# CIN and MLP kernel: later loading of the final-sum and MLP weights, and reordering of the Scalar engine's per-tile tail work

A Trainium2 kernel in raw Bass, reviewed for correctness before it was run.

## The reference

~~~python
import numpy as np
import jax
import jax.numpy as jnp
def _softmax(x, axis=-1):
    return jax.nn.softmax(x, axis=axis)
def _gelu(x):
    return jax.nn.gelu(x, approximate=True)
def _silu(x):
    return jax.nn.silu(x)
def _sigmoid(x):
    return jax.nn.sigmoid(x)
def _layernorm(x, axis=-1, eps=1e-05):
    m = jnp.mean(x, axis=axis, keepdims=True)
    v = jnp.var(x, axis=axis, keepdims=True)
    return (x - m) / jnp.sqrt(v + eps)
def _scatter_add(tgt, idx, src, axis=0):
    return tgt.at[idx].add(src)
def _segment_sum(src, seg, n):
    return jax.ops.segment_sum(src, seg, n)
kernel_name = 'mk_dlrm_tower_d1_rec_r8_571653'
def setup_inputs(seed: int=0):
    np.random.seed(seed)
    _w = jnp.asarray
    def _rec_inputs():
        import jax
        import jax.numpy as jnp
        _tk = jax.random.key(seed)
        dense_ctx = jax.random.normal(jax.random.fold_in(_tk, 190), (2048, 16), jnp.float32)
        ids = jnp.stack([jax.random.randint(jax.random.fold_in(_tk, 200 + f), (2048,), 0, v, jnp.int32) for f, v in enumerate([1000, 125000, 12500, 1250, 1000, 1250, 125000, 125000, 1250, 1250, 1000, 125000, 1250, 1000, 125000, 125000, 1000, 125000, 1250, 12500, 1250, 1250, 1250, 12500, 12500, 1250, 1000, 1250, 1000, 1000, 12500, 1250, 12500, 1250, 1000, 1000, 1000, 1250, 1250])], axis=1)
        tbl_0 = 0.05 * jax.random.normal(jax.random.fold_in(_tk, 500 + 0), (1000, 32), jnp.float32)
        tbl_1 = 0.05 * jax.random.normal(jax.random.fold_in(_tk, 500 + 1), (125000, 32), jnp.float32)
        tbl_2 = 0.05 * jax.random.normal(jax.random.fold_in(_tk, 500 + 2), (12500, 32), jnp.float32)
        tbl_3 = 0.05 * jax.random.normal(jax.random.fold_in(_tk, 500 + 3), (1250, 32), jnp.float32)
        tbl_4 = 0.05 * jax.random.normal(jax.random.fold_in(_tk, 500 + 4), (1000, 32), jnp.float32)
        tbl_5 = 0.05 * jax.random.normal(jax.random.fold_in(_tk, 500 + 5), (1250, 32), jnp.float32)
        tbl_6 = 0.05 * jax.random.normal(jax.random.fold_in(_tk, 500 + 6), (125000, 32), jnp.float32)
        tbl_7 = 0.05 * jax.random.normal(jax.random.fold_in(_tk, 500 + 7), (125000, 32), jnp.float32)
        tbl_8 = 0.05 * jax.random.normal(jax.random.fold_in(_tk, 500 + 8), (1250, 32), jnp.float32)
        tbl_9 = 0.05 * jax.random.normal(jax.random.fold_in(_tk, 500 + 9), (1250, 32), jnp.float32)
        tbl_10 = 0.05 * jax.random.normal(jax.random.fold_in(_tk, 500 + 10), (1000, 32), jnp.float32)
        tbl_11 = 0.05 * jax.random.normal(jax.random.fold_in(_tk, 500 + 11), (125000, 32), jnp.float32)
        tbl_12 = 0.05 * jax.random.normal(jax.random.fold_in(_tk, 500 + 12), (1250, 32), jnp.float32)
        tbl_13 = 0.05 * jax.random.normal(jax.random.fold_in(_tk, 500 + 13), (1000, 32), jnp.float32)
        tbl_14 = 0.05 * jax.random.normal(jax.random.fold_in(_tk, 500 + 14), (125000, 32), jnp.float32)
        tbl_15 = 0.05 * jax.random.normal(jax.random.fold_in(_tk, 500 + 15), (125000, 32), jnp.float32)
        tbl_16 = 0.05 * jax.random.normal(jax.random.fold_in(_tk, 500 + 16), (1000, 32), jnp.float32)
        tbl_17 = 0.05 * jax.random.normal(jax.random.fold_in(_tk, 500 + 17), (125000, 32), jnp.float32)
        tbl_18 = 0.05 * jax.random.normal(jax.random.fold_in(_tk, 500 + 18), (1250, 32), jnp.float32)
        tbl_19 = 0.05 * jax.random.normal(jax.random.fold_in(_tk, 500 + 19), (12500, 32), jnp.float32)
        tbl_20 = 0.05 * jax.random.normal(jax.random.fold_in(_tk, 500 + 20), (1250, 32), jnp.float32)
        tbl_21 = 0.05 * jax.random.normal(jax.random.fold_in(_tk, 500 + 21), (1250, 32), jnp.float32)
        tbl_22 = 0.05 * jax.random.normal(jax.random.fold_in(_tk, 500 + 22), (1250, 32), jnp.float32)
        tbl_23 = 0.05 * jax.random.normal(jax.random.fold_in(_tk, 500 + 23), (12500, 32), jnp.float32)
        tbl_24 = 0.05 * jax.random.normal(jax.random.fold_in(_tk, 500 + 24), (12500, 32), jnp.float32)
        tbl_25 = 0.05 * jax.random.normal(jax.random.fold_in(_tk, 500 + 25), (1250, 32), jnp.float32)
        tbl_26 = 0.05 * jax.random.normal(jax.random.fold_in(_tk, 500 + 26), (1000, 32), jnp.float32)
        tbl_27 = 0.05 * jax.random.normal(jax.random.fold_in(_tk, 500 + 27), (1250, 32), jnp.float32)
        tbl_28 = 0.05 * jax.random.normal(jax.random.fold_in(_tk, 500 + 28), (1000, 32), jnp.float32)
        tbl_29 = 0.05 * jax.random.normal(jax.random.fold_in(_tk, 500 + 29), (1000, 32), jnp.float32)
        tbl_30 = 0.05 * jax.random.normal(jax.random.fold_in(_tk, 500 + 30), (12500, 32), jnp.float32)
        tbl_31 = 0.05 * jax.random.normal(jax.random.fold_in(_tk, 500 + 31), (1250, 32), jnp.float32)
        tbl_32 = 0.05 * jax.random.normal(jax.random.fold_in(_tk, 500 + 32), (12500, 32), jnp.float32)
        tbl_33 = 0.05 * jax.random.normal(jax.random.fold_in(_tk, 500 + 33), (1250, 32), jnp.float32)
        tbl_34 = 0.05 * jax.random.normal(jax.random.fold_in(_tk, 500 + 34), (1000, 32), jnp.float32)
        tbl_35 = 0.05 * jax.random.normal(jax.random.fold_in(_tk, 500 + 35), (1000, 32), jnp.float32)
        tbl_36 = 0.05 * jax.random.normal(jax.random.fold_in(_tk, 500 + 36), (1000, 32), jnp.float32)
        tbl_37 = 0.05 * jax.random.normal(jax.random.fold_in(_tk, 500 + 37), (1250, 32), jnp.float32)
        tbl_38 = 0.05 * jax.random.normal(jax.random.fold_in(_tk, 500 + 38), (1250, 32), jnp.float32)
        _rk = jax.random.fold_in(_tk, 7)
        W_top1 = 0.0693375 * jax.random.normal(jax.random.fold_in(_tk, 801), (208, 512), jnp.float32)
        W_top2 = 0.0441942 * jax.random.normal(jax.random.fold_in(_tk, 802), (512, 256), jnp.float32)
        W_top3 = 0.0625 * jax.random.normal(jax.random.fold_in(_tk, 803), (256, 1), jnp.float32)
        b_top1 = jnp.zeros((512,), jnp.float32)
        b_top2 = jnp.zeros((256,), jnp.float32)
        return (dense_ctx, ids, tbl_0, tbl_1, tbl_2, tbl_3, tbl_4, tbl_5, tbl_6, tbl_7, tbl_8, tbl_9, tbl_10, tbl_11, tbl_12, tbl_13, tbl_14, tbl_15, tbl_16, tbl_17, tbl_18, tbl_19, tbl_20, tbl_21, tbl_22, tbl_23, tbl_24, tbl_25, tbl_26, tbl_27, tbl_28, tbl_29, tbl_30, tbl_31, tbl_32, tbl_33, tbl_34, tbl_35, tbl_36, tbl_37, tbl_38, W_top1, b_top1, W_top2, b_top2, W_top3)
    dense_ctx, ids, tbl_0, tbl_1, tbl_2, tbl_3, tbl_4, tbl_5, tbl_6, tbl_7, tbl_8, tbl_9, tbl_10, tbl_11, tbl_12, tbl_13, tbl_14, tbl_15, tbl_16, tbl_17, tbl_18, tbl_19, tbl_20, tbl_21, tbl_22, tbl_23, tbl_24, tbl_25, tbl_26, tbl_27, tbl_28, tbl_29, tbl_30, tbl_31, tbl_32, tbl_33, tbl_34, tbl_35, tbl_36, tbl_37, tbl_38, W_top1, b_top1, W_top2, b_top2, W_top3 = _rec_inputs()
    def _L0_rec_setup():
        import jax, jax.numpy as jnp
        import numpy as np
        LAYER_SIZES = (128, 128)
        def _cin_layer(h0, h, W):
            F0, Fi = (h0.shape[1], h.shape[1])
            K = W.shape[1]
            Wr = W.reshape(F0, Fi, K)
            return jnp.einsum('bid,bjd,ijk->bkd', h0, h, Wr)
        key = jax.random.key(seed)
        k1, k2, k3 = jax.random.split(key, 3)
        B, F0, D = (256, 39, 32)
        F1 = LAYER_SIZES[0] // 2
        x = jax.random.normal(k1, (B, F0, D), dtype=jnp.float32)
        W1 = jax.random.normal(k2, (F0 * F0, LAYER_SIZES[0]), dtype=jnp.float32) * 0.05
        W2 = jax.random.normal(k3, (F0 * F1, LAYER_SIZES[1]), dtype=jnp.float32) * 0.05
        return {'x': x, 'W1': W1, 'W2': W2}
    _L0_rec_all = _L0_rec_setup()
    _L0_rec_in = {k: v for k, v in _L0_rec_all.items() if k in ('W1', 'W2')}
    del _L0_rec_all
    return {'dense_ctx': dense_ctx, 'ids': ids, 'tbl_0': tbl_0, 'tbl_1': tbl_1, 'tbl_2': tbl_2, 'tbl_3': tbl_3, 'tbl_4': tbl_4, 'tbl_5': tbl_5, 'tbl_6': tbl_6, 'tbl_7': tbl_7, 'tbl_8': tbl_8, 'tbl_9': tbl_9, 'tbl_10': tbl_10, 'tbl_11': tbl_11, 'tbl_12': tbl_12, 'tbl_13': tbl_13, 'tbl_14': tbl_14, 'tbl_15': tbl_15, 'tbl_16': tbl_16, 'tbl_17': tbl_17, 'tbl_18': tbl_18, 'tbl_19': tbl_19, 'tbl_20': tbl_20, 'tbl_21': tbl_21, 'tbl_22': tbl_22, 'tbl_23': tbl_23, 'tbl_24': tbl_24, 'tbl_25': tbl_25, 'tbl_26': tbl_26, 'tbl_27': tbl_27, 'tbl_28': tbl_28, 'tbl_29': tbl_29, 'tbl_30': tbl_30, 'tbl_31': tbl_31, 'tbl_32': tbl_32, 'tbl_33': tbl_33, 'tbl_34': tbl_34, 'tbl_35': tbl_35, 'tbl_36': tbl_36, 'tbl_37': tbl_37, 'tbl_38': tbl_38, 'W_top1': W_top1, 'b_top1': b_top1, 'W_top2': W_top2, 'b_top2': b_top2, 'W_top3': W_top3, 'L0_rec_W1': _L0_rec_in['W1'], 'L0_rec_W2': _L0_rec_in['W2']}
def reference(dense_ctx, ids, tbl_0, tbl_1, tbl_2, tbl_3, tbl_4, tbl_5, tbl_6, tbl_7, tbl_8, tbl_9, tbl_10, tbl_11, tbl_12, tbl_13, tbl_14, tbl_15, tbl_16, tbl_17, tbl_18, tbl_19, tbl_20, tbl_21, tbl_22, tbl_23, tbl_24, tbl_25, tbl_26, tbl_27, tbl_28, tbl_29, tbl_30, tbl_31, tbl_32, tbl_33, tbl_34, tbl_35, tbl_36, tbl_37, tbl_38, W_top1, b_top1, W_top2, b_top2, W_top3, L0_rec_W1, L0_rec_W2):
    import jax
    import jax.numpy as jnp
    def _L0_rec_ref(x, W1, W2):
        import jax, jax.numpy as jnp
        import numpy as np
        LAYER_SIZES = (128, 128)
        def _cin_layer(h0, h, W):
            F0, Fi = (h0.shape[1], h.shape[1])
            K = W.shape[1]
            Wr = W.reshape(F0, Fi, K)
            return jnp.einsum('bid,bjd,ijk->bkd', h0, h, Wr)
        conv1 = _cin_layer(x, x, W1)
        half = LAYER_SIZES[0] // 2
        hidden1 = conv1[:, :half, :]
        final1 = conv1[:, half:, :]
        conv2 = _cin_layer(x, hidden1, W2)
        final = jnp.concatenate([final1, conv2], axis=1)
        return jnp.sum(final, axis=2)
    e = jnp.stack([tbl_0[ids[:, 0]], tbl_1[ids[:, 1]], tbl_2[ids[:, 2]], tbl_3[ids[:, 3]], tbl_4[ids[:, 4]], tbl_5[ids[:, 5]], tbl_6[ids[:, 6]], tbl_7[ids[:, 7]], tbl_8[ids[:, 8]], tbl_9[ids[:, 9]], tbl_10[ids[:, 10]], tbl_11[ids[:, 11]], tbl_12[ids[:, 12]], tbl_13[ids[:, 13]], tbl_14[ids[:, 14]], tbl_15[ids[:, 15]], tbl_16[ids[:, 16]], tbl_17[ids[:, 17]], tbl_18[ids[:, 18]], tbl_19[ids[:, 19]], tbl_20[ids[:, 20]], tbl_21[ids[:, 21]], tbl_22[ids[:, 22]], tbl_23[ids[:, 23]], tbl_24[ids[:, 24]], tbl_25[ids[:, 25]], tbl_26[ids[:, 26]], tbl_27[ids[:, 27]], tbl_28[ids[:, 28]], tbl_29[ids[:, 29]], tbl_30[ids[:, 30]], tbl_31[ids[:, 31]], tbl_32[ids[:, 32]], tbl_33[ids[:, 33]], tbl_34[ids[:, 34]], tbl_35[ids[:, 35]], tbl_36[ids[:, 36]], tbl_37[ids[:, 37]], tbl_38[ids[:, 38]]], axis=1)
    z = _L0_rec_ref(e, L0_rec_W1, L0_rec_W2)
    z = z.reshape(z.shape[0], -1)
    h = jnp.concatenate([z, dense_ctx], axis=1)
    h = jnp.maximum(h @ W_top1 + b_top1, 0.0)
    h = jnp.maximum(h @ W_top2 + b_top2, 0.0)
    y = h @ W_top3
    return y
_drawn_inputs = setup_inputs
def setup_inputs(seed=0):
    import zlib
    import numpy as np
    out = dict(_drawn_inputs(seed))
    spreads = {'b_top1': (0.0, 0.1), 'b_top2': (0.0, 0.1)}
    factors = {'tbl_0': 4.712,
     'tbl_1': 4.87,
     'tbl_2': 4.895,
     'tbl_3': 4.989,
     'tbl_4': 4.789,
     'tbl_5': 4.584,
     'tbl_6': 4.783,
     'tbl_7': 4.625,
     'tbl_8': 4.775,
     'tbl_9': 4.826,
     'tbl_10': 5.116,
     'tbl_11': 4.365,
     'tbl_12': 4.837,
     'tbl_13': 4.696,
     'tbl_14': 4.264,
     'tbl_15': 4.746,
     'tbl_16': 4.533,
     'tbl_17': 4.611,
     'tbl_18': 4.885,
     'tbl_19': 5.092,
     'tbl_20': 4.918,
     'tbl_21': 4.802,
     'tbl_22': 5.061,
     'tbl_23': 5.1,
     'tbl_24': 4.599,
     'tbl_25': 4.741,
     'tbl_26': 4.828,
     'tbl_27': 4.611,
     'tbl_28': 4.565,
     'tbl_29': 4.762,
     'tbl_30': 4.243,
     'tbl_31': 4.621,
     'tbl_32': 4.955,
     'tbl_33': 4.468,
     'tbl_34': 5.022,
     'tbl_35': 4.807,
     'tbl_36': 4.967,
     'tbl_37': 4.706,
     'tbl_38': 4.645,
     'L0_rec_W2': 5.653}
    for name, (base, spread) in spreads.items():
        noise = np.random.default_rng([zlib.crc32(name.encode()), seed]).standard_normal(out[name].shape)
        drawn = base * np.exp(spread * noise) if base else spread * noise
        out[name] = jnp.asarray(drawn.astype(out[name].dtype))
    for name, factor in factors.items():
        out[name] = (out[name] * factor).astype(out[name].dtype)
    return out
~~~

## The kernel before

This version passed the check below.

Parts that the change does not touch are left out, as marked.

~~~python
from contextlib import ExitStack
import concourse.bass as bass
from concourse import mybir
F32 = mybir.dt.float32
BF16 = mybir.dt.bfloat16
I16 = mybir.dt.int16
I32 = mybir.dt.int32
ALU = mybir.AluOpType
ACT = mybir.ActivationFunctionType
P = 128
F = 39
D = 32
Q = 4
HID = 64
HALF_HID = HID // 2
FIN1 = 64
CONV2 = 128
B = 2048
TILES = B // P
CHUNKS = 2 * TILES
PAIRS = TILES // 2
PLACES = 32
HALF = PLACES // 2
SAMPLES = HALF * Q
SLICE = HALF * D
COLS = Q * SLICE
THIRDS = 3
ROWS = THIRDS * F
PRODUCTS = [(0, 4), (0, 1), (0, 2), (1, 2), (0, 3), (1, 3), (2, 3)]
STEPS = len(PRODUCTS)
LAST = STEPS - 1
W1T = -(-F * F // P)
W1LAST = F * F - (W1T - 1) * P
FH = -(-F // 2)
SLOT = 32
TOP = F - SLOT
# ... lines 37 to 39 left out
GS = HID + F
GM = 2 * F
GROUPS = [3, 3, 2]
SPREAD = 2 * sum(GROUPS[:2])
DENSE = 16
PARTS = [slice(0, 19), slice(19, 32), slice(32, F)]
HOT = [26, 28, 29, 34, 35, 36]
N_HOT = len(HOT)
HOT_ROWS = 1000
HOT_P = 125
HOT_C = HOT_ROWS // HOT_P
HOT_TILES = TILES - 1
HOT_IDS = HOT_TILES * P
N_FIRST = 3
BANK_TILES = 5
HOT_BANKS = HOT_TILES // BANK_TILES
HOT_PLACE = [0, 1, 0, 1, 2, 1][:N_HOT]
HOT_DONE = [N_HOT - HOT_PLACE[::-1].index(u) for u in range(2)]
T1 = 512
T2 = 256
ROTATION = [(0, 0, 0), (1, 2, 5), (4, 10, 12), (15, 19, 18)]
LEFT, = set(range(1, F // 2 + 1)) - {min((ROTATION[v][g] - ROTATION[u][g]) % F, (ROTATION[u][g] - ROTATION[v][g]) % F)
                                     for u, v in PRODUCTS if v < 4 for g in range(THIRDS)}
ROTATION.append((0, LEFT))
COPIES = len(ROTATION)
AGAIN = max(r for rs in ROTATION for r in rs)
XROWS = F + AGAIN
BANKS = 2
PAIR = [(0, 2), (1, 3)]
RING = 4
AHEAD = 3
NEMB = 2
COPY_USES = [[t for t, uv in enumerate(PRODUCTS) if u in uv] for u in range(COPIES)]
LOAD_ORDER = sorted(range(COPIES), key=lambda u: COPY_USES[u][0])
def hot_ids_of(n):
    return B if n < N_FIRST else HOT_IDS
def since(count, first):
    return count >= first
def build(nc, dense, ids, hot_ids, hot_rows, tables, W_top1, b_top1, W_top2, b_top2, W_top3, W1, W2,
          fold_c, to_columns_c, to_samples_c, xt, hot_t, y_out):
    with ExitStack() as ctx:
        def sb(name, shape, dt):
            return ctx.enter_context(nc.sbuf_tensor(name, shape, dt))
        def sem(name):
            return ctx.enter_context(nc.semaphore(name))
# ... lines 85 to 144 left out
        hidden = ctx.enter_context(nc.psum_tensor("hidden", [P, 2, BANKS, 512], F32))
        sums = ctx.enter_context(nc.psum_tensor("sums", [P, 4, 512], F32))
# ... lines 147 to 170 left out
        w1_loaded = sem("w1_loaded")
        fin_loaded = sem("fin_loaded")
        fin_weights = sem("fin_weights")
        mlp_loaded = sem("mlp_loaded")
        zeroed = sem("zeroed")
        w1_split = sem("w1_split")
        w_folded = sem("w_folded")
# ... lines 178 to 182 left out
        spilled = [sem(f"spilled{u}") for u in range(2)]
        copied = [[sem(f"copied{u}_{s}") for s in range(len(x_copy[u]))] for u in range(COPIES)]
        multiplied = sem("multiplied")
        hid_pairs = sem("hid_pairs")
# ... lines 187 to 212 left out
        SPILLS = 2 * (len(PARTS) + 1)
        N_GROUPS = len(GROUPS)
        PAIRS_A_CHUNK = STEPS * BANKS
        def pairs_done(chunk, t, bank):
            return PAIRS_A_CHUNK * chunk + BANKS * t + bank + 1
        def gram_places(k, chunk, j):
            n = GROUPS[j] * Q
            col = k % 2 * HALF * Q + 2 * sum(GROUPS[:j]) * Q + k // 2 * P
            group = hidden[:, j] if chunk == CHUNKS - 1 and j < 2 else gram
            return slice(col, col + 2 * n), group[:, :, 0:n * F].rearrange("p u (b i) -> p i u b", i=F)
        def gathers(tile, s):
            part = PARTS[s]
            each = len([f for f in range(part.start, part.stop) if f not in HOT])
            first = len([f for f in range(part.start, part.stop) if f not in HOT[:N_FIRST]])
            return each * (tile // 2 + 1) + (first - each if tile % 2 == 0 else 0)
        def loads_done(u, tile, k):
            return 16 * len(ROTATION[u]) * (tile + 1 if len(x_copy[u]) == 2 else 2 * tile + k + 1)
        @block.sync
        def _(sp):
            sp.dma_start(ids_tile[0][:, :], ids_t[0]).then_inc(ids_loaded[0], 16)
            sp.dma_start(hot_in, hot_ids.rearrange("n (t p) -> (n t) p", p=P)).then_inc(hot_in_loaded, 16)
            sp.wait_ge(zeroed, 1)
            sp.wait_ge(hot_cast, 1)
            sp.dma_start(hot_t.rearrange("n (t p) -> (n t) p", p=P), hot_narrow).then_inc(hot_stored, 16)
            sp.wait_ge(hot_stored, 16)
            for n in range(N_HOT):
                sp.dma_start(hot_index[n], hot_t[n, B - hot_ids_of(n):].partition_broadcast(HOT_P)).then_inc(hot_index_loaded[n], 16)
                if n == 0:
                    w1_hid = W1[0:(W1T - 1) * P, 0:HID].rearrange("(t p) k -> p t k", p=P)
                    sp.dma_start(w1_in[:, 0:W1T - 1, :], w1_hid).then_inc(w1_loaded, 16)
                    sp.dma_start(w1_in[0:W1LAST, W1T - 1, :], W1[(W1T - 1) * P:F * F, 0:HID]).then_inc(w1_loaded, 16)
            sp.dma_start(ids_tile[1][:, :], ids_t[1]).then_inc(ids_loaded[1], 16)
            sp.wait_ge(zeroed, 4)
            sp.dma_start(w_fin2[:, 0:FH - 1, :],
                         W2[0:(FH - 1) * P, :].rearrange("(h p) n -> p h n", p=P)).then_inc(fin_loaded, 16)
            sp.dma_start(w_fin2[0:HID, FH - 1, :], W2[(FH - 1) * P:F * HID, :]).then_inc(fin_loaded, 16)
            w1_fin = W1[:, HID:HID + FIN1].rearrange("(i j) k -> j i k", j=F)
            for c in range(4):
                rows = slice(c * SLOT, (c + 1) * SLOT)
                top = slice(c * SLOT, c * SLOT + TOP)
                n = len(range(c, F, 4))
                n_top = len(range(c, TOP, 4))
                sp.dma_start(w_fin1[rows, 0:n, :], w1_fin[0:SLOT, c::4, :]).then_inc(fin_loaded, 16)
                sp.dma_start(w_fin1[top, F1A:F1A + n_top, :],
                             w1_fin[SLOT:F, SLOT + c::4, :]).then_inc(fin_loaded, 16)
                sp.dma_start(w_swapped[rows, 0:n_top, :],
                             w1_fin[SLOT + c::4, 0:SLOT, :].rearrange("i j k -> j i k")).then_inc(fin_loaded, 16)
            with nc.allow_non_contiguous_dma(reason="a few hundred words"):
                sp.dma_start(wt3[:, :], W_top3.rearrange("(m p) n -> p (m n)", p=P)).then_inc(mlp_loaded, 16)
                sp.dma_start(bias1[:, :], b_top1.rearrange("(m p) -> p m", p=P)).then_inc(mlp_loaded, 16)
                sp.dma_start(bias2[:, :], b_top2.rearrange("(m p) -> p m", p=P)).then_inc(mlp_loaded, 16)
            sp.dma_start(wt1a[:, :], W_top1[FIN1:FIN1 + CONV2, :]).then_inc(mlp_loaded, 16)
            sp.dma_start(wt1b[0:FIN1, :], W_top1[0:FIN1, :]).then_inc(mlp_loaded, 16)
            sp.dma_start(wt1b[FIN1:FIN1 + DENSE, :],
                         W_top1[FIN1 + CONV2:FIN1 + CONV2 + DENSE, :]).then_inc(mlp_loaded, 16)
            sp.dma_start(wt2[:, :, :], W_top2.rearrange("(m p) n -> p m n", p=P)).then_inc(mlp_loaded, 16)
            def spill(p, u):
                tile = 2 * p + u
                if since(tile, 2):
                    for v in range(COPIES):
                        for k in range(2):
                            if k or len(x_copy[v]) == 2:
                                sp.wait_ge(copied[v][k % len(x_copy[v])], loads_done(v, tile - 2, k))
                for s, part in enumerate(PARTS):
                    sp.wait_ge(gathered[u][s], 16 * gathers(tile, s))
                    if s == 1:
                        if tile:
                            sp.wait_ge(placed, tile)
                        else:
                            sp.wait_ge(first_placed, N_FIRST)
                    runs = [(part.start, part.stop, part.start)]
                    if s == 0:
                        runs.append((0, AGAIN, F))
                    for first, end, row in runs:
                        for h in range(2):
                            sp.dma_start(
                                xt[u, row:row + end - first, h, :].rearrange("f (s d) -> s f d", d=D),
                                emb[u][h::2, first * D:end * D].rearrange("s (f d) -> s f d", d=D),
                            ).then_inc(spilled[u], 16)
            def load_copies(p, u, k):
                chunk = 4 * p + 2 * u + k
                if k == 0:
                    sp.wait_ge(spilled[u], 16 * SPILLS * (p + 1))
                for v in LOAD_ORDER:
                    ahead = len(x_copy[v])
                    if since(chunk, ahead):
                        sp.wait_ge(multiplied, pairs_done(chunk - ahead, COPY_USES[v][-1], BANKS - 1))
                    elif v == 4:
                        sp.wait_ge(cleared, 3)
                    else:
                        sp.wait_ge(hot_summed, HOT_DONE[chunk])
                    for g, r in enumerate(ROTATION[v]):
                        sp.dma_start(x_copy[v][k % ahead][g::THIRDS, :],
                                     xt[u, r:r + F, k, :]).then_inc(copied[v][k % ahead], 16)
            def next_ids(p, u):
                sp.wait_ge(gathered[u][len(PARTS) - 1], 16 * gathers(2 * p + u, len(PARTS) - 1))
                sp.dma_start(ids_tile[u][:, :], ids_t[bass.ds(2 * p + 2 + u, 1)].rearrange("o p f -> (o p) f")
                             ).then_inc(ids_loaded[u], 16)
            def pair_body(p, last_pair):
                for u in range(2):
                    spill(p, u)
                    if not last_pair:
                        next_ids(p, u)
                    for k in range(2):
                        load_copies(p, u, k)
            pair_body(0, False)
            for p in range(1, PAIRS - 1):
                pair_body(p, False)
            pair_body(PAIRS - 1, True)
            sp.wait_ge(y_ready, 1)
            sp.dma_start(y_out.rearrange("(t p) c -> t (p c)", p=P), y_row[:, :]).then_inc(stored, 16)
            sp.wait_ge(stored, 16)
        @block.gpsimd
        def _(pool):
            def look_up(u, first=False):
                for f in range(F):
                    if f in (HOT[:N_FIRST] if first else HOT):
                        continue
                    s = [part.start <= f < part.stop for part in PARTS].index(True)
                    pool.indirect_dma_start(
                        out=emb[u][:, f * D:(f + 1) * D], out_offset=None, in_=tables[f],
                        in_offset=bass.IndirectOffsetOnAxis(ap=ids_tile[u][:, f:f + 1], axis=0),
                    ).then_inc(gathered[u][s], 16)
            for u in range(2):
                pool.wait_ge(ids_loaded[u], 16)
                look_up(u, u == 0)
            for p in range(PAIRS - 1):
                for u in range(2):
                    pool.wait_ge(ids_loaded[u], 16 * (p + 2))
                    pool.wait_ge(xt_ready, 2 * p + u + 1)
                    pool.wait_ge(spilled[u], 16 * SPILLS * (p + 1))
                    look_up(u)
        @block.tensor
        def _(pe):
            def hidden_step(k, chunk, t):
                if t == 0 and since(chunk, 2):
                    pe.wait_ge(hid_turned, 2 * chunk - 2)
                for bank in range(BANKS):
                    pe.wait_ge(multiplied, pairs_done(chunk, t, bank))
                    for c in range(2):
                        at = 2 * ((PAIRS_A_CHUNK * k + BANKS * t + bank) % RING) + c
                        mm = nc.tensor.matmul(hidden[64 * c:64 * c + 64, k % 2, bank, :],
                                              w_pairs[0:ROWS, t, bank * HALF_HID:bank * HALF_HID + HID],
                                              blocks[0:ROWS, at, :], start=(t == 0), stop=(t == LAST))
                    mm.then_inc(hid_pairs, 1)
            def gram_group(k, chunk, j):
# ... lines 359 to 363 left out
                into = gram
                if chunk == CHUNKS - 1 and j < 2:
                    into = hidden[:, j]
                elif chunk == CHUNKS - 1:
# ... lines 368 to 370 left out
                for r in range(2 * GROUPS[j]):
                    place = 2 * sum(GROUPS[:j]) + r
                    for half in range(2):
                        rows = slice(64 * half, 64 * half + 64)
                        mm = nc.tensor.matmul(into[0:GS, half, r * GM:(r + 1) * GM],
                                              gst[k // 2][rows, 2 * place + k % 2, 0:GS],
                                              xdiag[rows, place, :], start=True, stop=True)
                mm.then_inc(gram_filled, 1)
            def final_sums(tile, u, j):
                if j == 0:
# ... lines 381 to 383 left out
                    if since(tile, 1):
                        pe.wait_ge(fin_out, 3 * tile)
                        pe.wait_ge(l2_act, tile)
                cols = slice(u * P, (u + 1) * P)
                n_all = FH + F1
                for n in range(n_all * j // 3, n_all * (j + 1) // 3):
                    if n < FH:
                        mm = nc.tensor.matmul(fin_conv2, w_fin2[:, n, :], gram2[:, n, cols],
                                              start=(n == 0), stop=(n == FH - 1))
                    else:
                        h = n - FH
# ... lines 395 to 463 left out
            pe.wait_ge(w_ready, 2)
            def pair_body(p, first):
                for k in range(4):
                    chunk = 4 * p + k
                    for t in range(STEPS):
                        hidden_step(k, chunk, t)
                        if t in (2, 4, 6):
# ... lines 471 to 475 left out
                            if k == 3:
                                if first and j == 0:
                                    pe.wait_ge(fin_weights, 1)
                                final_sums(2 * p, 0, j)
                        if not first:
# ... lines 481 to 487 left out
            pair_body(0, True)
            pe.wait_ge(mlp_loaded, 16 * 7)
            for p in range(1, PAIRS):
                pair_body(p, False)
# ... lines 492 to 501 left out
            pe.wait_ge(y_copied, TILES)
            nc.tensor.matmul(fin[0:TILES, 0:P], y_col[:, :], to_samples[:, :], start=True, stop=True).then_inc(y_turned, 1)
        @block.scalar
        def _(act):
            def sort_hidden(k, chunk):
                if since(chunk, 1):
                    act.wait_ge(hid_turned, 2 * chunk - 1)
                for bank in range(BANKS):
                    act.wait_ge(hid_pairs, pairs_done(chunk, LAST, bank))
                    for c in range(2):
                        q, other = 2 * c + bank, 2 * c + 1 - bank
# ... lines 513 to 516 left out
                for q in (1, 3):
                    rows = slice(32 * q, 32 * q + 32)
                    op = nc.scalar.activation(hidden[rows, k % 2, 0, :], hidden[rows, k % 2, 1, :], ACT.Copy)
                op.then_inc(hid_sorted, 1)
            def place(tile):
                rows = emb[tile % 2][:, :].rearrange("p (f d) -> p f d", d=D)
                for n in range(N_HOT):
                    if n and HOT[n] == HOT[n - 1] + 1:
                        continue
                    end = next(m for m in range(n + 1, N_HOT + 1) if m == N_HOT or HOT[m] != HOT[n] + m - n)
                    op = nc.scalar.activation(rows[:, HOT[n]:HOT[n] + end - n, :], looked_up[:, tile - 1, n:end, :], ACT.Copy)
                op.then_inc(placed, 1)
            def spread_x(k, tile, chunk, part):
                places = slice(0, SPREAD) if part == 0 else slice(SPREAD, HALF)
                if part == 0 and k % 2 == 0:
                    act.wait_ge(xt_ready, tile + 1)
                    if tile + 2 < TILES:
# ... lines 534 to 537 left out
                for q in range(Q):
                    rows = slice(32 * q, 32 * q + 32)
                    op = nc.scalar.activation(
                        xdiag[rows, places, q % 2 * F:(q % 2 + 1) * F],
                        gst[k // 2][rows, 2 * places.start + k % 2:2 * places.stop:2, HID:GS], ACT.Copy)
                op.then_inc(xdiag_ready, 1)
            def gram_copy(k, tile, chunk, j):
                act.wait_ge(gram_filled, N_GROUPS * chunk + j + 1)
                if k % 2 == 0 and j == 0 and since(tile, 2):
                    act.wait_ge(fin_done, tile - 1)
                cols, g = gram_places(k, chunk, j)
                def copy(out, i, rows, last_copy=False):
                    op = nc.scalar.activation(out[:, :, cols].rearrange("p h (u b) -> p h u b", u=2), g[rows, i], ACT.Copy)
                    if last_copy:
                        op.then_inc(gram_out, 1)
                if chunk < CHUNKS - 1:
                    copy(gram2[0:HID, :], slice(0, F, 2), slice(0, HID))
                    copy(gram2[HID:P, 0:FH - 1], slice(1, F, 2), slice(0, HID))
                for c in range(4):
                    rows = slice(c * SLOT, (c + 1) * SLOT)
                    copy(gram1[rows, 0:len(range(c, F, 4))], slice(c, F, 4), slice(HID, HID + SLOT))
                    rows = slice(c * SLOT, c * SLOT + TOP)
                    copy(gram1[rows, F1A:F1A + len(range(c, TOP, 4))], slice(SLOT + c, F, 4),
                         slice(HID + SLOT, GS), last_copy=(c == 3))
            def fin_half_copy(tile):
                act.wait_ge(fin_done, tile + 1)
                nc.scalar.activation(fin_half[:, :], fin_final1[64:128, :], ACT.Copy).then_inc(fin_half_out, 1)
            def relu1(tile):
                act.wait_ge(l1_done, tile + 1)
                for m in range(T1 // P):
                    op = nc.scalar.activation(act1[:, m, :], outs1[:, m, :], ACT.Relu, bias=bias1[:, m:m + 1])
                op.then_inc(l1_act, 1)
            def relu2(tile):
                act.wait_ge(l2_done, tile + 1)
                for m in range(T2 // P):
                    op = nc.scalar.activation(act2[:, m, :], outs2[:, m, :], ACT.Relu, bias=bias2[:, m:m + 1])
                op.then_inc(l2_act, 1)
            def pair_body(p, first):
                for k in range(4):
                    chunk, tile, done = 4 * p + k, 2 * p + k // 2, 2 * p - 2 + k // 2
                    for t in range(STEPS):
                        if k % 2 == 0 and not first:
                            if t == 0:
                                fin_half_copy(done)
                            if t == 5:
                                relu1(done)
                        if t == LAST:
                            sort_hidden(k, chunk)
                            if chunk == CHUNKS - 1:
                                fin_half_copy(TILES - 2)
                        if t in (2, 4, 6) and (k or not first):
                            gram_copy((k - 1) % 4, 2 * p + (k - 1) // 2, chunk - 1, t // 2 - 1)
                        if t in (4, 6):
                            spread_x(k, tile, chunk, t // 2 - 2)
                        if k % 2 == 0 and not first and t == LAST:
                            relu2(done)
            act.dma_start(row_number[:, :], hot_rows).then_inc(hot_loaded, 16)
            for n, f in enumerate(HOT):
                act.dma_start(hot_table[:, 0, n * HOT_C * D:(n + 1) * HOT_C * D],
                              tables[f].rearrange("(p c) d -> p (c d)", c=HOT_C)).then_inc(hot_loaded, 16)
            act.dma_start(to_columns[:, :], to_columns_c).then_inc(consts_loaded, 16)
            act.dma_start(to_samples[:, :], to_samples_c).then_inc(consts_loaded, 16)
            act.dma_start(dense_in, dense.rearrange("(t p) c -> p t c", p=P)).then_inc(consts_loaded, 16)
            act.wait_ge(hot_index_loaded[1], 16)
            act.dma_start(fold, fold_c).then_inc(fold_loaded, 16)
            act.wait_ge(dense_turned, 1)
            for c in range(4):
                op = nc.scalar.activation(
                    dense_rows[32 * c:32 * c + DENSE, :, :].rearrange("p (a b) n -> p a b n", a=2),
                    hidden[0:DENSE, :, :, c * P:(c + 1) * P], ACT.Copy)
            op.then_inc(dense_ready, 1)
            for n in range(N_HOT):
                act.wait_ge(hot_summed, n + 1)
                if n < N_FIRST:
                    nc.scalar.activation(emb[0][:, HOT[n] * D:(HOT[n] + 1) * D], first_rows(n), ACT.Copy).then_inc(first_placed, 1)
                if n:
                    act.wait_ge(hot_ready, n)
# ... lines 615 to 617 left out
            act.wait_ge(cleared, 3)
            pair_body(0, True)
            act.wait_ge(mlp_loaded, 16 * 7)
            for p in range(1, PAIRS):
                pair_body(p, False)
            gram_copy(3, TILES - 1, CHUNKS - 1, 0)
            gram_copy(3, TILES - 1, CHUNKS - 1, 1)
            relu1(TILES - 2)
            gram_copy(3, TILES - 1, CHUNKS - 1, 2)
            relu2(TILES - 2)
            fin_half_copy(TILES - 1)
            relu1(TILES - 1)
            relu2(TILES - 1)
        @block.vector
        def _(dve):
            def turn_x(p, u):
                tile = 2 * p + u
                for s, part in enumerate(PARTS):
                    dve.wait_ge(gathered[u][s], 16 * gathers(tile, s))
                if tile:
                    dve.wait_ge(placed, tile)
                else:
                    dve.wait_ge(first_placed, N_FIRST)
                if since(tile, 2):
                    dve.wait_ge(gram_filled, 2 * N_GROUPS * (tile - 1))
                nc.vector.transpose(gst[u][:, :, HID:GS].rearrange("p r f -> p f r"),
                                    emb[u][:, :].rearrange("p (f d) -> p f d", d=D)).then_inc(xt_ready, 1)
            def two_slices(tile, bank):
                return tile[:, :].rearrange("p (c b n) -> p c b n", c=2, b=BANKS)[:, :, bank, :]
            def multiply(p, k, t):
                chunk = 4 * p + k
                u, v = PRODUCTS[t]
                for w in (u, v):
                    if COPY_USES[w][0] == t:
                        dve.wait_ge(copied[w][k % len(x_copy[w])], loads_done(w, 2 * p + k // 2, k % 2))
                for bank in range(BANKS):
                    n = PAIRS_A_CHUNK * k + BANKS * t + bank
                    if since(chunk, 1) or n >= RING:
                        dve.wait_ge(hid_pairs, pairs_done(chunk, t, bank) - RING)
                    at = 2 * (n % RING)
                    a, b = x_copy[u][k % len(x_copy[u])], x_copy[v][k % len(x_copy[v])]
                    if chunk >= CHUNKS - 2:
                        op = nc.vector.tensor_tensor(blocks[0:ROWS, at:at + 2, :], two_slices(a, bank),
# ... lines 661 to 666 left out
            def copy_gram2(j):
                dve.wait_ge(gram_filled, N_GROUPS * (CHUNKS - 1) + j + 1)
                cols, g = gram_places(3, CHUNKS - 1, j)
                nc.vector.tensor_copy(gram2[0:HID, :, cols].rearrange("p h (u b) -> p h u b", u=2), g[0:HID, 0:F:2])
                nc.vector.tensor_copy(gram2[HID:P, 0:FH - 1, cols].rearrange("p h (u b) -> p h u b", u=2),
                                      g[0:HID, 1:F:2]).then_inc(gram2_out, 1)
            def turn_hidden(k, chunk):
                for high in (1, 0):
                    dve.wait_ge(hid_sorted, 2 * chunk + 2 - high)
                    if high and since(chunk, 4):
                        dve.wait_ge(gram_filled, N_GROUPS * (chunk - 3))
                    source = hid_high[:, :] if high else hidden[:, k % 2, 0, :]
                    nc.vector.transpose(gst[k // 2][:, k % 2::2, high * HALF_HID:high * HALF_HID + HALF_HID],
                                        source.rearrange("p (r d) -> p r d", d=D)).then_inc(hid_turned, 1)
            def final_copy(tile):
                dve.wait_ge(fin_half_out, tile + 1)
                nc.vector.tensor_tensor(z_rest[0:FIN1, :], fin_final1[0:FIN1, :], fin_half[:, :],
                                        ALU.add).then_inc(fin_out, 1)
                nc.vector.tensor_scalar(z_conv2[:, :], fin_conv2, 1.0, None, ALU.mult).then_inc(fin_out, 1)
                at = tile % 4 * 32
                nc.vector.tensor_scalar(z_rest[FIN1:FIN1 + DENSE, :], dense_rows[at:at + DENSE, tile // 4, :],
                                        1.0, None, ALU.mult).then_inc(fin_out, 1)
            def y_copy(tile):
                dve.wait_ge(y_done, tile + 1)
                nc.vector.tensor_scalar(y_col[:, bass.ds(tile, 1)], misc[:, 0:1], 1.0, None,
                                        ALU.mult).then_inc(y_copied, 1)
            nc.vector.memset(w1_in[96:P, W1T - 1, :], 0.0).then_inc(zeroed, 1)
            nc.vector.memset(w_fin2[:, FH - 1, :], 0.0).then_inc(zeroed, 1)
            nc.vector.memset(w_fin1[:, :, :], 0.0).then_inc(zeroed, 1)
            nc.vector.memset(w_swapped[:, :, :], 0.0).then_inc(zeroed, 1)
            dve.wait_ge(hot_in_loaded, 16)
            nc.vector.tensor_copy(hot_narrow, hot_in).then_inc(hot_cast, 1)
            nc.vector.memset(arena[:, o_end:], 0.0).then_inc(cleared, 1)
            dve.wait_ge(hot_loaded, 16 * (N_HOT + 1))
            flat = upper.rearrange("p s n c d -> p s (n c d)")
            nc.vector.tensor_tensor(hot_table[:, 1], hot_table[:, 0], flat[:, 0], ALU.subtract).then_inc(hot_split, 1)
            dve.wait_ge(hot_split, 1)
            nc.vector.tensor_tensor(hot_table[:, 2], hot_table[:, 1], flat[:, 1], ALU.subtract).then_inc(hot_split, 1)
            def indices_to_ones(n):
                dve.wait_ge(hot_index_loaded[n], 16)
                for c in range(HOT_C):
                    nc.vector.tensor_scalar(hot_ones[n][:, c, :], hot_index[n], row_number[0:HOT_P, c:c + 1], None,
                                            ALU.is_equal).then_inc(ones_ready, 1)
            def add_parts(n):
                dve.wait_ge(hot_copied, n + 1)
                banks = hot_banks(n)
                nc.vector.tensor_tensor(hot_sum, banks[:, :, :, 1, :], hot_sum, ALU.add).then_inc(hot_added, 1)
                dve.wait_ge(hot_added, n + 1)
                nc.vector.tensor_tensor(looked_up[:, :, n, :].rearrange("p (b t) d -> p b t d", b=HOT_BANKS),
                                        banks[:, :, :, 0, :], hot_sum, ALU.add).then_inc(hot_ready, 1)
            indices_to_ones(0)
            dve.wait_ge(w1_loaded, 32)
            nc.vector.tensor_copy(w1_parts[:, 0], w1_in).then_inc(w1_split, 1)
            dve.wait_ge(w1_split, 1)
            nc.vector.tensor_tensor(w1_rem, w1_in, w1_parts[:, 0], ALU.subtract).then_inc(w1_split, 1)
            dve.wait_ge(w1_split, 2)
            nc.vector.tensor_copy(w1_parts[:, 1], w1_rem).then_inc(w1_split, 1)
            dve.wait_ge(w1_split, 3)
            nc.vector.tensor_tensor(w1_in, w1_rem, w1_parts[:, 1], ALU.subtract).then_inc(w1_split, 1)
            dve.wait_ge(w1_split, 4)
            nc.vector.tensor_copy(w1_parts[:, 2], w1_in).then_inc(w1_split, 1)
            indices_to_ones(1)
            nc.vector.memset(xdiag[:, :, :], 0.0).then_inc(cleared, 1)
            nc.vector.memset(x_copy[4][0], 0.0).then_inc(cleared, 1)
            dve.wait_ge(hot_summed, 1)
            indices_to_ones(2)
            add_parts(0)
            dve.wait_ge(hot_summed, 2)
            indices_to_ones(3)
            add_parts(1)
            dve.wait_ge(w_folded, 1)
            folded = misc[:, 0:STEPS * HID].rearrange("p (m k) -> p m k", k=HID)
            nc.vector.tensor_copy(w_pairs[:, :, 0:HID], folded).then_inc(w_ready, 1)
            nc.vector.tensor_copy(w_pairs[:, :, HID:], folded[:, :, 0:HALF_HID]).then_inc(w_ready, 1)
            indices_to_ones(4)
            add_parts(2)
            dve.wait_ge(hot_summed, 4)
            indices_to_ones(5)
            for n in range(3, N_HOT):
                add_parts(n)
            dve.wait_ge(fin_loaded, 16 * 14)
            nc.vector.tensor_tensor(w_fin1[:, F1A - F1B:F1A, :], w_fin1[:, F1A - F1B:F1A, :], w_swapped[:, :, :],
                                    ALU.add).then_inc(fin_weights, 1)
            def pair_body(p, first, last_pair):
                for k in range(4):
                    done = 2 * p - 2 + k // 2
                    for t in range(STEPS):
                        if t == 0 and (k or not first):
                            turn_hidden((k - 1) % 4, 4 * p + k - 1)
                        of, step = (k, t + AHEAD) if t + AHEAD < STEPS else (k + 1, t + AHEAD - STEPS)
                        if step == 0 and of % 2 == 0 and not (last_pair and of == 4):
                            turn_x(p + of // 4, of // 2 % 2)
                        if not (last_pair and of == 4):
                            multiply(p, of, step)
                        if t == 1 and k % 2 == 0 and not first:
                            final_copy(done)
                        if t == 3 and k % 2 and not first:
                            y_copy(done)
            dve.wait_ge(ones_ready, HOT_C * N_HOT)
            turn_x(0, 0)
            for t in range(AHEAD):
                multiply(0, 0, t)
            pair_body(0, True, False)
            for p in range(1, PAIRS - 1):
                pair_body(p, False, False)
            pair_body(PAIRS - 1, False, True)
            turn_hidden(3, CHUNKS - 1)
            final_copy(TILES - 2)
            for j in range(N_GROUPS):
                copy_gram2(j)
            y_copy(TILES - 2)
            final_copy(TILES - 1)
            y_copy(TILES - 1)
            dve.wait_ge(y_turned, 1)
            nc.vector.tensor_copy(y_row[:, :], fin[0:TILES, 0:P]).then_inc(y_ready, 1)
def constants():
    import numpy as np
    fold = np.zeros((W1T * P, STEPS * P), "bfloat16")
    def pair(i, j, column):
        fold[i * F + j, column] = fold[j * F + i, column] = 1
    for t, (u, v) in enumerate(PRODUCTS):
        for g in range(min(len(ROTATION[u]), len(ROTATION[v]))):
            for i in range(F):
                pair((i + ROTATION[u][g]) % F, (i + ROTATION[v][g]) % F, t * P + THIRDS * i + g)
    fold = np.ascontiguousarray(fold.reshape(W1T, P, STEPS * P).transpose(1, 0, 2))
    order = [32 * (2 * h + q) + 2 * (2 * sum(GROUPS[:j]) + r) + k for k in range(2) for j in range(len(GROUPS))
             for h in range(2) for r in range(2 * GROUPS[j]) for q in range(2)]
    to_columns = np.eye(P, dtype="float32")[:, order]
# ... lines 795 to 797 left out
def kernel(**inputs):
    import numpy as np
    import concourse.bacc as bacc
    from concourse.bass_utils import run_bass_kernel_spmd
    nc = bacc.Bacc("TRN2", target_bir_lowering=False, num_devices=1)
    fold, to_columns, to_samples, numbers = constants()
    arrays = {n: np.ascontiguousarray(inputs[n]) for n in
              ["dense_ctx", "ids", *[f"tbl_{f}" for f in range(F)], "W_top1", "b_top1", "W_top2", "b_top2",
               "W_top3", "L0_rec_W1", "L0_rec_W2"]}
    arrays |= {"fold": fold, "to_columns": to_columns, "to_samples": to_samples, "hot_rows": numbers,
               "hot_ids": np.ascontiguousarray(inputs["ids"][:, HOT].T)}
    arrays = {f"in_{n}": a for n, a in arrays.items()}
    d = {n: nc.dram_tensor(n, a.shape, mybir.dt.from_np(a.dtype), kind="ExternalInput").ap()
         for n, a in arrays.items()}
    y = nc.dram_tensor("out_y", (B, 1), F32, kind="ExternalOutput").ap()
    xt = nc.dram_tensor("xt", (2, XROWS, 2, SAMPLES * D), F32, kind="Internal").ap()
    hot_t = nc.dram_tensor("hot_t", (N_HOT, B), I16, kind="Internal").ap()
# ... lines 815 to 820 left out
~~~

## The change

The weights of the final sums and of the MLP are not needed until the end of the first pair, so their loads move behind the first chunk's x copies on the Sync queue, and the Vector engine adds the swapped half of W1 inside the first pair instead of before the main loop. The Scalar engine copies the upper half of each tile's final sums in the chunk that produces them, and runs the first ReLU one step sooner. The aim is to start the first multiplies sooner and to shorten the chain from final sums to MLP, with the same arithmetic.

~~~diff
--- before.py
+++ after.py
@@ -241,32 +241,33 @@
                     w1_hid = W1[0:(W1T - 1) * P, 0:HID].rearrange("(t p) k -> p t k", p=P)
                     sp.dma_start(w1_in[:, 0:W1T - 1, :], w1_hid).then_inc(w1_loaded, 16)
                     sp.dma_start(w1_in[0:W1LAST, W1T - 1, :], W1[(W1T - 1) * P:F * F, 0:HID]).then_inc(w1_loaded, 16)
             sp.dma_start(ids_tile[1][:, :], ids_t[1]).then_inc(ids_loaded[1], 16)
-            sp.wait_ge(zeroed, 4)
-            sp.dma_start(w_fin2[:, 0:FH - 1, :],
-                         W2[0:(FH - 1) * P, :].rearrange("(h p) n -> p h n", p=P)).then_inc(fin_loaded, 16)
-            sp.dma_start(w_fin2[0:HID, FH - 1, :], W2[(FH - 1) * P:F * HID, :]).then_inc(fin_loaded, 16)
-            w1_fin = W1[:, HID:HID + FIN1].rearrange("(i j) k -> j i k", j=F)
-            for c in range(4):
-                rows = slice(c * SLOT, (c + 1) * SLOT)
-                top = slice(c * SLOT, c * SLOT + TOP)
-                n = len(range(c, F, 4))
-                n_top = len(range(c, TOP, 4))
-                sp.dma_start(w_fin1[rows, 0:n, :], w1_fin[0:SLOT, c::4, :]).then_inc(fin_loaded, 16)
-                sp.dma_start(w_fin1[top, F1A:F1A + n_top, :],
-                             w1_fin[SLOT:F, SLOT + c::4, :]).then_inc(fin_loaded, 16)
-                sp.dma_start(w_swapped[rows, 0:n_top, :],
-                             w1_fin[SLOT + c::4, 0:SLOT, :].rearrange("i j k -> j i k")).then_inc(fin_loaded, 16)
-            with nc.allow_non_contiguous_dma(reason="a few hundred words"):
-                sp.dma_start(wt3[:, :], W_top3.rearrange("(m p) n -> p (m n)", p=P)).then_inc(mlp_loaded, 16)
-                sp.dma_start(bias1[:, :], b_top1.rearrange("(m p) -> p m", p=P)).then_inc(mlp_loaded, 16)
-                sp.dma_start(bias2[:, :], b_top2.rearrange("(m p) -> p m", p=P)).then_inc(mlp_loaded, 16)
-            sp.dma_start(wt1a[:, :], W_top1[FIN1:FIN1 + CONV2, :]).then_inc(mlp_loaded, 16)
-            sp.dma_start(wt1b[0:FIN1, :], W_top1[0:FIN1, :]).then_inc(mlp_loaded, 16)
-            sp.dma_start(wt1b[FIN1:FIN1 + DENSE, :],
-                         W_top1[FIN1 + CONV2:FIN1 + CONV2 + DENSE, :]).then_inc(mlp_loaded, 16)
-            sp.dma_start(wt2[:, :, :], W_top2.rearrange("(m p) n -> p m n", p=P)).then_inc(mlp_loaded, 16)
+            def load_weights():
+                sp.wait_ge(zeroed, 4)
+                sp.dma_start(w_fin2[:, 0:FH - 1, :],
+                             W2[0:(FH - 1) * P, :].rearrange("(h p) n -> p h n", p=P)).then_inc(fin_loaded, 16)
+                sp.dma_start(w_fin2[0:HID, FH - 1, :], W2[(FH - 1) * P:F * HID, :]).then_inc(fin_loaded, 16)
+                w1_fin = W1[:, HID:HID + FIN1].rearrange("(i j) k -> j i k", j=F)
+                for c in range(4):
+                    rows = slice(c * SLOT, (c + 1) * SLOT)
+                    top = slice(c * SLOT, c * SLOT + TOP)
+                    n = len(range(c, F, 4))
+                    n_top = len(range(c, TOP, 4))
+                    sp.dma_start(w_fin1[rows, 0:n, :], w1_fin[0:SLOT, c::4, :]).then_inc(fin_loaded, 16)
+                    sp.dma_start(w_fin1[top, F1A:F1A + n_top, :],
+                                 w1_fin[SLOT:F, SLOT + c::4, :]).then_inc(fin_loaded, 16)
+                    sp.dma_start(w_swapped[rows, 0:n_top, :],
+                                 w1_fin[SLOT + c::4, 0:SLOT, :].rearrange("i j k -> j i k")).then_inc(fin_loaded, 16)
+                with nc.allow_non_contiguous_dma(reason="a few hundred words"):
+                    sp.dma_start(wt3[:, :], W_top3.rearrange("(m p) n -> p (m n)", p=P)).then_inc(mlp_loaded, 16)
+                    sp.dma_start(bias1[:, :], b_top1.rearrange("(m p) -> p m", p=P)).then_inc(mlp_loaded, 16)
+                    sp.dma_start(bias2[:, :], b_top2.rearrange("(m p) -> p m", p=P)).then_inc(mlp_loaded, 16)
+                sp.dma_start(wt1a[:, :], W_top1[FIN1:FIN1 + CONV2, :]).then_inc(mlp_loaded, 16)
+                sp.dma_start(wt1b[0:FIN1, :], W_top1[0:FIN1, :]).then_inc(mlp_loaded, 16)
+                sp.dma_start(wt1b[FIN1:FIN1 + DENSE, :],
+                             W_top1[FIN1 + CONV2:FIN1 + CONV2 + DENSE, :]).then_inc(mlp_loaded, 16)
+                sp.dma_start(wt2[:, :, :], W_top2.rearrange("(m p) n -> p m n", p=P)).then_inc(mlp_loaded, 16)
             def spill(p, u):
                 tile = 2 * p + u
                 if since(tile, 2):
                     for v in range(COPIES):
@@ -307,19 +308,21 @@
             def next_ids(p, u):
                 sp.wait_ge(gathered[u][len(PARTS) - 1], 16 * gathers(2 * p + u, len(PARTS) - 1))
                 sp.dma_start(ids_tile[u][:, :], ids_t[bass.ds(2 * p + 2 + u, 1)].rearrange("o p f -> (o p) f")
                              ).then_inc(ids_loaded[u], 16)
-            def pair_body(p, last_pair):
+            def pair_body(p, first, last_pair):
                 for u in range(2):
                     spill(p, u)
                     if not last_pair:
                         next_ids(p, u)
                     for k in range(2):
                         load_copies(p, u, k)
-            pair_body(0, False)
+                        if first and u == 0 and k == 0:
+                            load_weights()
+            pair_body(0, True, False)
             for p in range(1, PAIRS - 1):
-                pair_body(p, False)
-            pair_body(PAIRS - 1, True)
+                pair_body(p, False, False)
+            pair_body(PAIRS - 1, False, True)
             sp.wait_ge(y_ready, 1)
             sp.dma_start(y_out.rearrange("(t p) c -> t (p c)", p=P), y_row[:, :]).then_inc(stored, 16)
             sp.wait_ge(stored, 16)
         @block.gpsimd
@@ -575,19 +578,20 @@
             def pair_body(p, first):
                 for k in range(4):
                     chunk, tile, done = 4 * p + k, 2 * p + k // 2, 2 * p - 2 + k // 2
                     for t in range(STEPS):
-                        if k % 2 == 0 and not first:
-                            if t == 0:
-                                fin_half_copy(done)
-                            if t == 5:
-                                relu1(done)
                         if t == LAST:
                             sort_hidden(k, chunk)
                             if chunk == CHUNKS - 1:
                                 fin_half_copy(TILES - 2)
                         if t in (2, 4, 6) and (k or not first):
                             gram_copy((k - 1) % 4, 2 * p + (k - 1) // 2, chunk - 1, t // 2 - 1)
+                        if k % 2 == 0 and not first and t == 4:
+                            relu1(done)
+                        if k == 1 and not first and t == LAST:
+                            fin_half_copy(2 * p - 1)
+                        if k == 3 and p < PAIRS - 1 and t == LAST:
+                            fin_half_copy(2 * p)
                         if t in (4, 6):
                             spread_x(k, tile, chunk, t // 2 - 2)
                         if k % 2 == 0 and not first and t == LAST:
                             relu2(done)
@@ -743,11 +747,12 @@
             dve.wait_ge(hot_summed, 4)
             indices_to_ones(5)
             for n in range(3, N_HOT):
                 add_parts(n)
-            dve.wait_ge(fin_loaded, 16 * 14)
-            nc.vector.tensor_tensor(w_fin1[:, F1A - F1B:F1A, :], w_fin1[:, F1A - F1B:F1A, :], w_swapped[:, :, :],
-                                    ALU.add).then_inc(fin_weights, 1)
+            def add_swapped():
+                dve.wait_ge(fin_loaded, 16 * 14)
+                nc.vector.tensor_tensor(w_fin1[:, F1A - F1B:F1A, :], w_fin1[:, F1A - F1B:F1A, :], w_swapped[:, :, :],
+                                        ALU.add).then_inc(fin_weights, 1)
             def pair_body(p, first, last_pair):
                 for k in range(4):
                     done = 2 * p - 2 + k // 2
                     for t in range(STEPS):
@@ -761,8 +766,10 @@
                         if t == 1 and k % 2 == 0 and not first:
                             final_copy(done)
                         if t == 3 and k % 2 and not first:
                             y_copy(done)
+                        if t == 3 and k == 2 and first:
+                            add_swapped()
             dve.wait_ge(ones_ready, HOT_C * N_HOT)
             turn_x(0, 0)
             for t in range(AHEAD):
                 multiply(0, 0, t)
~~~

## The check

The check is the build for the chip, then a run in the instruction-level simulator with its race detector on. The run must end, and the outputs must be finite and agree with the reference within bounds. The ways it can end:

A. it passes
B. a data race: two accesses to the same memory (SBUF, PSUM or DRAM) that nothing orders, a PSUM bank conflict among them
C. a semaphore race: a wait that different increments can meet, or an increment or clear that is not ordered with a wait and can change what the wait sees
D. deadlock or hang: instructions wait on each other for ever, whether the build finds the cycle, the simulator stops, or the run times out
E. NaN or inf turns up in an output or on the way
F. wrong values: finite, but they differ from the reference by more than the check allows
G. a read of memory that was never written or still holds another tile's data, or an access out of bounds
H. the build refuses the kernel: no space, an operand or instruction that the hardware rules do not allow, or a check of the builder such as low-precision accumulation
I. the chip stops the program with an error

## The review, before the run

**Weight loads.** `load_weights()` runs once, after `load_copies(0, 0, 0)`. Its only wait is `sp.wait_ge(zeroed, 4)`, met by four memsets at the head of the Vector stream, so it cannot block. `fin_loaded` gets 2 + 4·3 = 14 increments of 16, matching `16 * 14`. `mlp_loaded` gets 7, matching `16 * 7`. PE and ACT wait for `mlp_loaded` only after `pair_body(0, True)`. No setup step before the loop needs either semaphore, so the later issue starves nobody.

**`add_swapped`.** It runs at p=0, k=2, t=3, after `multiply(0, 2, 6)`. That multiply needs `hid_pairs` only up to chunk 2 minus the ring. PE first reads `w_fin2` in `final_sums(0, 0, 0)` at k=3, t=2, and `w_fin1` after that, both behind `pe.wait_ge(fin_weights, 1)`. The add waits for all 14 loads, so the `w_fin2` loads are covered transitively. There is no cycle: the Vector engine reaches the add without anything PE does in k=3.

**Coverage of `fin_half_copy`.** With PAIRS=8, k=3 of p=0..6 gives tiles 0, 2, …, 12. k=1 of p=1..7 gives 1, 3, …, 13. The last chunk gives 14 and the tail gives 15. Each tile appears once and in ascending order, so `fin_half_out >= tile + 1` keeps its meaning.

**Does the earlier copy deadlock?** At k=3 the copy waits for `fin_done` from `final_sums(2p, 0, 2)` at PE t=6. Before that, PE needs `hidden_step`, gram group 2 of the previous chunk, and `l2_act >= 2p`. Those rest on multiplies, on `gram_copy` j=1 at ACT t=4, and on `relu2(2p-1)` at k=2, all earlier in ACT order. The `spread_x` part still to come feeds the next chunk's gram. For k=1 the odd tile's final sums lie in an elided part. The chunk schedule (gram copied in k=0) and the old read at k=2, t=0 both put them in k=1, with the same argument.

**Reuse of `fin_half` and the fin PSUM bank.** `fin_half_copy(tile)` follows `fin_done`. PE starts those sums only after `pe.wait_ge(fin_out, 3 * tile)`, so `final_copy(tile-1)` has finished reading `fin_half` and the bank. The Vector engine reads the new sums only after `fin_half_out`. A later PE write to that bank for the second MLP layer would follow `fin_out`, then layer 1, then `l1_act`. No two engines meet in the bank.

**`relu1` at t=4.** It follows `gram_copy` j=1, so the gram space for group 2 is already released. PE's layer 1 needs `final_copy(done)` at Vector t=1 and, at most, PE steps of the same chunk. None of these needs this chunk's `spread_x`. `act1` is safe because `l1_done` follows the previous layer 2 in PE order.

**xdiag.** `gram_copy` j=1 and j=2 still precede `spread_x` parts 0 and 1, so places 0–11 and 12–15 are rewritten only after their grams. `turn_x` still waits for `gram_filled`. In the first pair no MLP semaphore backs up the xdiag ordering, so it cannot have rested on the old position of `fin_half_copy` or `relu1`.

**Least trust.** The allocations are elided, and an arena is shared with setup data. Of the weights, only `w_swapped` lives longer than before: it is now read after `gst`, `blocks` and the gram buffers are in use. It cannot share with the hot-table setup buffers, since the old loads coexisted with them. It could only overlap a buffer first written in the main loop. At two 64-wide rows, 512 bytes per partition if fp32, there is little reason to overlay it. The other weights only become live later.

Values and layouts are unchanged, so numerics and bounds stay as they were.

A 0.88, B 0.04, C 0.01, D 0.03, E 0.01, F 0.01, G 0.01, H 0.01, I 0.00

Forecast: A

## The result

The version passed the check. It also gave the right result on a Trainium2 chip.

## Which parts matter

Each of these was run through the same check:

- the change without its part at lines 747 to 765 (from `dve.wait_ge(fin_loaded, 16 * 14)`) of the kernel before: passed the check

## Why

The pass rests on four places where the new order could have gone wrong.

**Weight loads behind the first copies.** In Sync order, `load_weights()` now stands after `spill(0, 0)`, `next_ids(0, 0)` and `load_copies(0, 0, 0)`. It is therefore reached only after `gathered`, `first_placed`, `spilled[0]`, `cleared` and `hot_summed` have reached their counts. For chunk 0 the last is `HOT_DONE[0]`, which is 3.

The Vector instructions printed as feeding these counts (among them the `cleared` memsets, the `indices_to_ones` calls and, through `hot_ready`, `add_parts(0)`) all stand earlier in Vector code than the wait on `fin_loaded`. The run with lines 747 to 765 left out confirms this. In that run Vector waits for `fin_loaded` at the old place, before `turn_x(0, 0)`, while Sync issues the loads late, and it still passed. Moving the add into the loop is therefore not needed for a correct result. In the old place Vector would simply wait there until the weights had arrived.

A slip that would have closed a cycle (not run): that wait placed before `indices_to_ones(2)`. Sync would need `hot_summed` at 3 before it issues the loads, and Vector would hold back the ones behind that lookup until the loads had landed.

**The add and its reader.** `add_swapped()` runs once, at k=2, t=3 of the first pair. It waits for `16 * 14`, and the function issues 2 + 4·3 = 14 such DMAs. PE passes `pe.wait_ge(fin_weights, 1)` at k=3, t=2 of the first pair, before `final_sums`. Since the add follows all 14 loads, that one wait covers `w_fin2` as well as `w_fin1`. The seven MLP loads meet `16 * 7` before p=1.

**The count of `fin_half_out`.** Each call adds 1, and `final_copy(tile)` waits for `tile + 1`. The k=3 calls give tiles 0, 2, …, 12 and the k=1 calls give 1, 3, …, 13. The `CHUNKS - 1` branch gives 14 and the tail gives 15.

Without `p < PAIRS - 1`, tile 14 would be copied twice and the count would reach 16 before tile 15's copy. `final_copy(15)` could then add the old `fin_half` (not run).

**`fin_half` and the sums under it.** The earlier copy of a tile waits for `fin_done`. PE starts those sums only after `pe.wait_ge(fin_out, 3 * tile)`, and `fin_out` reaches that value when `final_copy(tile - 1)` has finished. The old `fin_half` has been read by then. For tile 2p that read is at Vector k=2, t=1, and the new copy comes at Scalar k=3.

The position within the Scalar chunk matters too. Outside the last chunk, `group` in `group[:, :, 0:n * F]` is `gram`, used from column 0 for every group, so PE has to have group j emptied before it fills group j+1. The two new calls stand at `t == LAST`, after `gram_copy` for all three groups. Placed at t=0 of k=3, Scalar would wait for sums that PE finishes at t=6, ahead of the copies that let PE go on (not run).

`relu1` at t=4 also stands after the copy of group 1.

What is not settled: PE's own waits for gram and layer 1, the PSUM layout of `sums` and the SBUF allocations lie in left-out lines. The passed check, race detector included, is the evidence for them in this version. The Sync move and the Scalar reorder were not tried alone.

## On a chip

The Trainium skill's page "DMA: Bandwidth & Descriptors" says that intermediate counts do not tell which bytes have landed. Here the code waits for the full totals `16 * 14` and `16 * 7`, and the run on a Trainium2 chip gave the right result.

## The review in hindsight

The forecast was right. The deciding steps were the list of tiles for `fin_half_copy`, each once and in ascending order, and the chain from `final_copy(tile-1)` through `fin_out` and `fin_done` to the next copy.

One step was thinner than it sounded. "Its only wait is `sp.wait_ge(zeroed, 4)` … so it cannot block" looks only inside `load_weights`. The function now stands behind every wait of `spill(0, 0)` and `load_copies(0, 0, 0)`, and those are what a cycle through Vector's `fin_loaded` wait would run through.

The review did rule that cycle out, by noting that no setup step before the loop needs either semaphore and that Vector reaches the add without PE's k=3 work, but it did not list those waits. Tracing `first_placed`, `cleared` and `hot_summed` back to their Vector instructions would have shown the point step by step. It would also have shown that the add could have stayed where it was, as the run without that part later showed.

The concern over what `w_swapped` might share was fair, since the allocations are left out.

## What to carry to other kernels

When a load moves later in one engine's program, list every wait that now stands in front of it. For each, check that the instruction that meets it comes before the first wait on that load in its own engine's program, and trace in the same way what that instruction itself waits for. When a per-tile call moves to another chunk, write out its tile numbers over all trips, first and last included, because the consumer's wait trusts the count. For DMAs that share a semaphore and can be in flight together, wait for the total with all of them.
